# A change to a kernel

A Trainium2 kernel in raw Bass. Each change is traced through the code before it is run; then its result is given, and at the end why.

## The inputs

From the reference program:

~~~python
kernel_name = 'mk_perceiver_d1_seqx_r8_2a6f53'
~~~

The reference program's inputs, by name, type and shape:

~~~text
x: float32 [32, 64, 256]
ctx_2048: float32 [32, 1601, 256]
mask_BxS2_bk0: bool [32, 1601]
L0_attn_in_proj_w: float32 [1344, 256]
L0_attn_conv_w: float32 [768, 1, 4]
L0_attn_conv_b: float32 [768]
L0_attn_dt_bias: float32 [64]
L0_attn_A_log: float32 [64]
L0_attn_D: float32 [64]
L0_attn_norm_w: float32 [512]
L0_attn_out_proj_w: float32 [256, 512]
L0_ffn_gate_weight: float32 [32, 256]
L0_ffn_gate_up_proj: float32 [32, 192, 256]
L0_ffn_down_proj: float32 [32, 256, 96]
~~~

## The kernel

This version passes the check below. Parts that the changes do not touch are left out, as marked.

~~~python
from contextlib import ExitStack
import concourse.bass as bass
from concourse import mybir
F32 = mybir.dt.float32
I32 = mybir.dt.int32
U32 = mybir.dt.uint32
U8 = mybir.dt.uint8
ALU = mybir.AluOpType
ACT = mybir.ActivationFunctionType
AX = mybir.AxisListType
P = 128
D = 256
KD = D // P
B, SEQ, CTX = 32, 64, 1601
TOK = B * SEQ
TILES = TOK // P
TB = P // SEQ
CHUNKS = -(-CTX // P)
LAST = CHUNKS - 1
LAST_ROWS = CTX - LAST * P
INTER, STATE, HEADS, HD, TAPS = 512, 128, 64, 8, 4
CONV = INTER + 2 * STATE
CB = CONV // P
IB = INTER // P
PROJ = INTER + CONV + HEADS
LEVELS = (32, 16, 8, 4, 2, 1)
NL = len(LEVELS)
EXPERTS, TOP, EI, KEEP = 32, 8, 96, 0.8
GE = 4
GROUPS = EXPERTS // GE
GW = GE * EI
HB = GW // P
# ... lines 33 to 39 stand in the diff
        def sem(name):
            return stack.enter_context(nc.semaphore(name))
        fresh = []
        def loop_sem(name):
            fresh.append(sem(name))
            return fresh[-1]
        def start_loop_sems(eng):
            for s in fresh:
                eng.sem_inc(s, 1)
            fresh.clear()
        bank = [stack.enter_context(nc.psum_tensor(f"bank{n}", [P, 512], F32)) for n in range(8)]
        ident = sb("ident", [P, P])
        ones = sb("ones", [P, P])
        level_sum = sb("level_sum", [P, NL, P])
        level_mask = sb("level_mask", [P, NL, P])
        expert_no = sb("expert_no", [P, EXPERTS, TOP])
        minus_half = sb("minus_half", [P, TILES])
        w_in_sb = sb("w_in_sb", [P, KD, PROJ])
        w_out_sb = sb("w_out_sb", [P, IB, D])
        w_router_sb = sb("w_router_sb", [P, KD, EXPERTS])
        conv_w_sb = sb("conv_w_sb", [P, CB, TAPS])
        conv_b_sb = sb("conv_b_sb", [P, CB])
        dt_bias_sb = sb("dt_bias_sb", [P, HEADS])
        neg_a = sb("neg_a", [P, HEADS])
        half_d = sb("half_d", [P, HEADS])
        norm_sb = sb("norm_sb", [P, IB])
        x_all = sb("x_all", [P, TILES, D])
        xt_all = sb("xt_all", [P, TILES, D])
        dt_all = sb("dt_all", [P, TILES, HEADS])
        adt_all = sb("adt_all", [P, TILES, HEADS])
        comb_all = sb("comb_all", [P, TILES, EXPERTS])
        xn = sb("xn", [P, D])
        xt = sb("xt", [P, KD, P])
        stats = sb("stats", [P, 6])
        moments = sb("moments", [P, 2])
        var_eps = sb("var_eps", [P, 1])
        rstd = sb("rstd", [P, 1])
        phase = stack.enter_context(ExitStack())
        def tmp(name, shape, dt=F32):
            return phase.enter_context(nc.sbuf_tensor(name, shape, dt))
        CW = TB * D + TB * (D + 1)
        chunks = tmp("chunks", [P, 2, CHUNKS, CW])
        ctx_t_sb = [[chunks[:, p, c, 0:TB * D].rearrange("p (b k m) -> p b k m", b=TB, k=KD)
                     for c in range(CHUNKS)] for p in range(2)]
        ctx_sb = [[chunks[:, p, c, TB * D:CW].rearrange("p (b d) -> p b d", b=TB)
                   for c in range(CHUNKS)] for p in range(2)]
        mask_u8 = tmp("mask_u8", [P, CHUNKS, B], U8)
# ... lines 87 to 134 stand in the diff
        rows_ready = loop_sem("rows_ready")
# ... lines 136 to 141 stand in the diff
        ln2_stats = loop_sem("ln2_stats")
        ln2_moments = loop_sem("ln2_moments")
        ln2_var = loop_sem("ln2_var")
        ln2_rstd = loop_sem("ln2_rstd")
        ln2_normed = loop_sem("ln2_normed")
        ln2_turned = loop_sem("ln2_turned")
# ... lines 148 to 159 stand in the diff
                start_loop_sems(sp)
# ... lines 161 to 189 stand in the diff
                pool.memset(ones[:], 1.0).then_inc(ones_set, 1)
                pool.memset(minus_half[:], -0.5).then_inc(half_set, 1)
                for p in range(2):
                    for c in range(CHUNKS):
                        last = pool.memset(ctx_sb[p][c][:, :, D:D + 1], 1.0)
                last.then_inc(ones_col, 1)
                pool.wait_ge(half_set, 1)
                pool.wait_ge(ln1_step, 3)
                pool.tensor_tensor(rstd1[:], var1[:], minus_half[:], ALU.pow).then_inc(ln1_rstd, 1)
                with pool.Fori(0, TILES) as t:
                    pool.wait_ge(ln2_var, after(t + 1))
                    pool.tensor_tensor(rstd[:], var_eps[:], minus_half[:, 0:1], ALU.pow).then_inc(ln2_rstd, 1)
                    pool.wait_ge(ln2_ready, after(t + 1))
                    pool.tensor_copy(xt_all[:, t, :], xt[:].rearrange("p k m -> p (k m)")).then_inc(xt_kept, 1)
# ... lines 204 to 218 stand in the diff
                last.then_inc(ln1_step, 1)
                dve.wait_ge(ln1_step, 1)
                for t in range(TILES):
                    last = dve.bn_aggr(moments1[:, t, :], stats1[:, t, :])
                last.then_inc(ln1_step, 1)
# ... lines 224 to 406 stand in the diff
        phase = stack.enter_context(ExitStack())
        step_abs = tmp("step_abs", [P, TILES * HEADS])
        step_exp = tmp("step_exp", [P, TILES * HEADS])
        step_log = tmp("step_log", [P, TILES * HEADS])
        z_abs = sem("z_abs")
        z_exp = sem("z_exp")
        z_log = sem("z_log")
        a_exp = sem("a_exp")
        step_done = sem("step_done")
        gu_loaded = sem("gu_loaded")
        down_loaded = sem("down_loaded")
        dt_flat = dt_all[:].rearrange("p t h -> p (t h)")
        conv = tmp("conv", [P, CB, P])
        conv_tanh = tmp("conv_tanh", [P, CB, P])
        act2 = tmp("act2", [P, CB, P])
        decay = tmp("decay", [P, NL, HEADS])
# ... lines 423 to 425 left out
        own = tmp("own", [P, HEADS])
# ... lines 427 to 434 left out
        y_sum = tmp("y_sum", [P, 1])
# ... lines 436 to 512 left out
        xr_kept = sem("xr_kept")
# ... lines 514 to 516 left out
        with nc.Block() as block:
            @block.sync
            def _(sp):
                start_loop_sems(sp)
        with nc.Block() as block:
            @block.sync
            def _(sp):
                for n, e in enumerate(range(0, EXPERTS, 8)):
                    sp.dma_start(w_gu_sb[:, :, e:e + 8, :],
                                 w_gu.rearrange("(k p) e f -> p k e f", p=P)[:, :, e:e + 8, :]).then_inc(gu_loaded, 16)
                sp.dma_start(w_down_sb[:], w_down.rearrange("(n p) d -> p n d", p=P)).then_inc(down_loaded, 16)
            @block.scalar
            def _(act):
                act.activation(neg_a[:], neg_a[:], ACT.Exp).then_inc(a_exp, 1)
                act.activation(step_abs[:], dt_flat, ACT.Abs).then_inc(z_abs, 1)
                act.wait_ge(z_abs, 1)
# ... lines 533 to 538 stand in the diff
                    act.copy(xs[:].rearrange("p k m -> p (k m)"), xt_all[:, t, :]).then_inc(xs_ready, 1)
                    act.wait_ge(conv_projected, after(t + 1))
                    act.wait_ge(conv_acted, after(t))
                    for m in CONV_ORDER:
                        act.activation(conv[:, m, :], ps_conv_block(m), ACT.Identity, bias=conv_b_sb[:, m:m + 1],
                                       scale=conv_w_sb[:, m, TAPS - 1:TAPS]).then_inc(conv_first, 1)
                    act.wait_ge(decay_summed, after(t + 1))
                    act.activation(decay[:], ps_decay, ACT.Exp).then_inc(decay_ready, 1)
                    act.wait_ge(conv_step, after((t + 1) * (TAPS - 1) * CB))
                    act.activation(conv_tanh[:], conv[:], ACT.Tanh, scale=0.5).then_inc(conv_tanhed, 1)
                    act.wait_ge(gate_projected, after(t + 1))
                    act.activation(gate_tanh[:], ps_gate[:], ACT.Tanh, scale=0.5).then_inc(gate_tanhed, 1)
                    act.wait_ge(y_gated_ready, after(t + 1))
                    act.activation(y_square[:], y_gated[:], ACT.Square, accum_out=y_sum[:]).then_inc(y_summed, 1)
                    act.wait_ge(y_turned, after(t + 1))
                    act.copy(yt[:], ps_yt).then_inc(yt_ready, 1)
                    act.wait_ge(ln3_turned, after(t + 1))
                    act.copy(xr[:], ps_x3).then_inc(xr_ready, 1)
                    act.wait_ge(xr_ready, after(t + 1))
                    waited(act)
                    act.copy(xt_all[:, t, :], xr[:].rearrange("p k m -> p (k m)")).then_inc(xr_kept, 1)
                    act.wait_ge(router_step, after(t * ROUTER_STEPS + 1))
                    act.activation(r_exp[:], ps_logit, ACT.Exp, bias=r_max[:, 0:1], accum_out=r_sum[:]
                                   ).then_inc(r_exped, 1)
            @block.gpsimd
            def _(pool):
                with pool.Fori(0, TILES) as t:
                    pool.wait_ge(decay_ready, after(t + 1))
                    pool.wait_ge(xdt_ready, after(t + 1))
                    for j in range(NL - 1):
                        pool.tensor_tensor(by_head(xdec[:, j, :]), by_head(xdt[:]), spread(decay[:, j, :]),
                                           ALU.mult).then_inc(xdec_ready, 1)
# ... lines 571 to 693 left out
            def _(pe):
                pe.wait_ge(step_done, 6 + IB)
                with pe.Fori(0, TILES) as t:
# ... lines 697 to 699 left out
                    for m in range(CB):
                        for k in range(KD):
                            last = pe.matmul(ps_conv_block(m), w_in_sb[:, k, INTER + m * P:INTER + (m + 1) * P],
# ... lines 703 to 705 left out
                    for k in range(KD):
                        last = pe.matmul(ps_gate[:], xs[:, k, :], w_in_sb[:, k, 0:INTER],
# ... lines 708 to 710 left out
                    for j in range(NL):
                        last = pe.matmul(ps_decay[:, j, :], level_sum[:, j, :], adt_all[:, t, :],
# ... lines 713 to 716 left out
                    for m in range(IB):
                        last = pe.transpose(ps_x[:, m * P:(m + 1) * P], act2[:, m, :], ident[:])
# ... lines 719 to 732 left out
                    for m in range(IB):
                        last = pe.transpose(ps_yt[:, m, :], y_gated[:, m * P:(m + 1) * P], ident[:])
                    last.then_inc(y_turned, 1)
                    pe.wait_ge(yt_ready, after(t + 1))
                    for m in range(IB):
                        last = pe.matmul(ps_mix, yt[:, m, :], w_out_sb[:, m, :], start=(m == 0), stop=(m == IB - 1))
                    last.then_inc(mixed, 1)
                    pe.wait_ge(ln3_normed, after(t + 1))
                    for k in range(KD):
                        last = pe.transpose(ps_x3[:, k, :], xn[:, k * P:(k + 1) * P], ident[:])
                    last.then_inc(ln3_turned, 1)
                    pe.wait_ge(xr_ready, after(t + 1))
                    for k in range(KD):
                        last = pe.matmul(ps_logit, xr[:, k, :], w_router_sb[:, k, :], start=(k == 0), stop=(k == KD - 1))
                    last.then_inc(routed, 1)
# ... lines 748 to 750 left out
        gate = tmp("gate", [P, 2, GW])
# ... lines 752 to 754 left out
        ps_gate_e = [bank[0][:, 0:GW], bank[1][:, 0:GW]]
        ps_up_e = [bank[2][:, 0:GW], bank[3][:, 0:GW]]
        ps_ht = [bank[4][:, 0:GW], bank[5][:, 0:GW]]
        ps_y = bank[6][:, 0:D]
# ... lines 759 to 765 left out
        downed = sem("downed")
        summed = loop_sem("summed")
        added = loop_sem("added")
        stored = sem("stored")
        with nc.Block() as block:
            @block.sync
            def _(sp):
                start_loop_sems(sp)
        with nc.Block() as block:
            @block.sync
            def _(sp):
                out_v = out.rearrange("(t p) d -> t p d", p=P)
                with sp.Fori(0, TILES) as t:
                    sp.wait_ge(added, after(t + 1))
                    sp.dma_start(out_v[t], x_all[:, t, :]).then_inc(stored, 16)
# ... lines 781 to 786 stand in the diff
                    act.copy(xe[:].rearrange("p k m -> p (k m)"), xt_all[:, t, :]).then_inc(xe_ready, 1)
                    for g in range(GROUPS + 1):
                        if g < GROUPS:
                            act.wait_ge(gu_projected, after(t * GROUPS + g + 1))
                            act.activation(gate[:, g % 2, :], ps_gate_e[g % 2], ACT.Silu).then_inc(gate_silued, 1)
                        if g >= 1:
                            act.wait_ge(h_turned, after(t * GROUPS + g))
                            act.copy(ht[:, (g - 1) % 2, :], ps_ht[(g - 1) % 2]).then_inc(ht_ready, 1)
            @block.gpsimd
            def _(pool):
                with pool.Fori(0, TILES) as t:
                    for g in range(GROUPS):
                        pool.wait_ge(up_gated, after(t * GROUPS + g + 1))
                        pool.tensor_tensor(hidden[:, g % 2, :].rearrange("p (e f) -> p e f", e=GE),
                                           up_gate[:, g % 2, :].rearrange("p (e f) -> p e f", e=GE),
                                           comb_all[:, t, g * GE:(g + 1) * GE].unsqueeze(2).broadcast_to([P, GE, EI]),
                                           ALU.mult).then_inc(weighted, 1)
            @block.vector
            def _(dve):
                with dve.Fori(0, TILES) as t:
                    for g in range(GROUPS):
# ... lines 808 to 810 left out
                        dve.tensor_tensor(up_gate[:, g % 2, :], gate[:, g % 2, :], ps_up_e[g % 2], ALU.mult
                                          ).then_inc(up_gated, 1)
                    dve.wait_ge(summed, after(t + 1))
                    dve.tensor_tensor(x_all[:, t, :], ps_y, x_all[:, t, :], ALU.add).then_inc(added, 1)
            @block.tensor
            def _(pe):
                pe.wait_ge(gu_loaded, 64)
                pe.wait_ge(down_loaded, 16)
                with pe.Fori(0, TILES) as t:
                    def project(g):
# ... lines 821 to 824 left out
                        for ps, f in ((ps_gate_e, 0), (ps_up_e, EI)):
                            for k in range(KD):
                                last = pe.matmul(ps[g % 2].rearrange("p (e f) -> p e f", e=GE), xe[:, k, :],
# ... lines 828 to 830 left out
                    def turn(g):
                        pe.wait_ge(weighted, after(t * GROUPS + g + 1))
                        for m in range(HB):
                            last = pe.transpose(ps_ht[g % 2][:, m * P:(m + 1) * P],
                                                hidden[:, g % 2, m * P:(m + 1) * P], ident[:])
                        last.then_inc(h_turned, 1)
                    def down(g):
# ... lines 838 to 840 left out
                        for m in range(HB):
                            last = pe.matmul(ps_y, ht[:, g % 2, m * P:(m + 1) * P], w_down_sb[:, g * HB + m, :],
# ... lines 843 to 851 left out
def after(n):
    return n + 1
# ... lines 854 to 856 left out
def level_constants():
    import numpy as np
    at = np.arange(P)
    total = np.zeros((P, NL, P), np.float32)
    mask = np.zeros((P, NL, P), np.float32)
    for j, half in enumerate(LEVELS):
# ... lines 863 to 867 left out
        after = same & second[None, :] & (k > middle[None, :]) & (k <= tok)
        before = same & ~second[None, :] & (k > tok) & (k <= middle[None, :])
        total[:, j, :] = after | before
        mask[:, j, :] = 0.25 * (same & ~second[:, None] & second[None, :])
    return total, mask
def kernel(x, ctx_2048, mask_BxS2_bk0, L0_attn_in_proj_w, L0_attn_conv_w, L0_attn_conv_b, L0_attn_dt_bias,
           L0_attn_A_log, L0_attn_D, L0_attn_norm_w, L0_attn_out_proj_w, L0_ffn_gate_weight,
           L0_ffn_gate_up_proj, L0_ffn_down_proj):
    import numpy as np
    import concourse.bacc as bacc
    from concourse.bass_utils import run_bass_kernel_spmd
    a = np.asarray
    total, mask = level_constants()
    ctx = a(ctx_2048).reshape(TILES, TB, CTX, D)
    arrays = {
        "x": a(x).reshape(TOK, D),
        "ctx": ctx,
        "ctx_t": ctx.transpose(0, 1, 3, 2),
        "mask_t": a(mask_BxS2_bk0).T,
        "w_in": a(L0_attn_in_proj_w).T,
        "conv_w": a(L0_attn_conv_w).reshape(CONV, TAPS),
        "conv_b": a(L0_attn_conv_b).reshape(CB, P).T,
        "dt_bias": np.broadcast_to(a(L0_attn_dt_bias), (P, HEADS)),
        "a_log": np.broadcast_to(a(L0_attn_A_log), (P, HEADS)),
        "skip_d": np.broadcast_to(a(L0_attn_D), (P, HEADS)),
        "norm_w": a(L0_attn_norm_w).reshape(IB, P).T,
        "w_out": a(L0_attn_out_proj_w).T,
# ... lines 895 to 900 stand in the diff
        "c_expert": np.broadcast_to(np.arange(EXPERTS, dtype=np.float32)[None, :, None], (P, EXPERTS, TOP)),
    }
    arrays = {f"in_{k}": np.ascontiguousarray(v) for k, v in arrays.items()}
    nc = bacc.Bacc("TRN2", target_bir_lowering=False, num_devices=1)
    args = [nc.dram_tensor(k, v.shape, mybir.dt.from_np(v.dtype), kind="ExternalInput").ap()
            for k, v in arrays.items()]
    out = nc.dram_tensor("out_dram", (TOK, D), F32, kind="ExternalOutput").ap()
    build(nc, *args, out)
    r = run_bass_kernel_spmd(nc, [arrays], core_ids=[0])
    return r.results[0]["out_dram"].reshape(B, SEQ, D)
~~~

## The check

Each version is built for the chip and then run in the instruction-level simulator with its race detector on. The run must end, and the outputs must be finite and agree with the reference within bounds. A version can fail by a data race, a semaphore race, a deadlock, NaN or inf, wrong values, a read of memory that it has not written, or a refusal by the build. The simulator fills memory that was never written with NaN and refuses most reads of bytes that still belong to an earlier tile.

## Change 1, to the kernel above

~~~diff
--- before.py
+++ after.py
@@ -33,7 +33,7 @@
 EPS = 1e-5
 MASKED = 1e30
 def build(nc, x, ctx, ctx_t, mask_t, w_in, conv_w, conv_b, dt_bias, a_log, skip_d, norm_w, w_out,
-          w_router, w_gu, w_down, c_ident, c_sum, c_mask, c_expert, out):
+          w_router, w_gu, w_down, c_before, c_ident, c_sum, c_mask, c_expert, out):
     with ExitStack() as stack:
         def sb(name, shape, dt=F32):
             return stack.enter_context(nc.sbuf_tensor(name, shape, dt))
@@ -87,48 +87,58 @@
         mask_f = tmp("mask_f", [P, CHUNKS * B])
         mask_bias = tmp("mask_bias", [P, CHUNKS, B])
         count = tmp("count", [1, CHUNKS * TILES])
-        flags = tmp("flags", [1, CHUNKS * TILES], I32)
+        before_last = tmp("before_last", [1, CHUNKS, TILES])
+        any_active = tmp("any_active", [1, CHUNKS * TILES])
+        first_f = tmp("first_f", [1, TILES])
+        first_chunk = tmp("first_chunk", [1, TILES], I32)
         stats1 = tmp("stats1", [P, TILES, 6])
         moments1 = tmp("moments1", [P, TILES, 2])
         var1 = tmp("var1", [P, TILES])
         rstd1 = tmp("rstd1", [P, TILES])
+        qn = tmp("qn", [P, D])
+        qt = tmp("qt", [P, KD, P])
         col_max = tmp("col_max", [P, P])
         q_max = tmp("q_max", [P, 1])
         max_diag = tmp("max_diag", [P, P])
         max_rows = tmp("max_rows", [P, P])
-        probs = tmp("probs", [P, CHUNKS, P])
+        masked = [tmp(f"masked{p}", [P, CHUNKS, P]) for p in range(2)]
         valid = tmp("valid", [P, 1])
         denom = tmp("denom", [P, 1])
         weight = tmp("weight", [P, 1])
+        scrap = tmp("scrap", [P, 2])
         ps_qt = bank[0][:, 0:D].rearrange("p (k m) -> p k m", k=KD)
-        ps_xt = bank[0][:, D:2 * D].rearrange("p (k m) -> p k m", k=KD)
+        ps_fence_s = bank[0][:, 510:512]
         ps_s = [bank[1 + c // 4][:, (c % 4) * P:(c % 4 + 1) * P] for c in range(CHUNKS)]
         ps_o = bank[5]
+        ps_fence_o = bank[5][:, 510:512]
         ps_max = bank[6][:, 0:P]
         ps_rows = bank[6][:, P:2 * P]
-        ps_dt = bank[6][:, 2 * P:2 * P + HEADS]
-        ps_fence = bank[5][:, 510:512]
+        ps_xt = bank[7][:, 0:D].rearrange("p (k m) -> p k m", k=KD)
+        ps_dt = bank[7][:, D:D + HEADS]
         ps_count = bank[7][0:1, 0:CHUNKS * B]
         x_loaded = sem("x_loaded")
         mask_cleared = sem("mask_cleared")
         mask_loaded = sem("mask_loaded")
         const_loaded = sem("const_loaded")
+        weights_loaded = sem("weights_loaded")
         ones_set = sem("ones_set")
         half_set = sem("half_set")
-        mask_ready = sem("mask_ready")
+        mask_step = sem("mask_step")
         counted = sem("counted")
-        flags_ready = sem("flags_ready")
+        first_ready = sem("first_ready")
         ln1_step = sem("ln1_step")
         ln1_rstd = sem("ln1_rstd")
         ones_col = sem("ones_col")
         ctx_loaded = [sem("ctx_loaded0"), sem("ctx_loaded1")]
-        gathered = loop_sem("gathered")
+        wait_taken = sem("wait_taken")
         q_normed = loop_sem("q_normed")
         q_turned = loop_sem("q_turned")
         q_ready = loop_sem("q_ready")
         scored = loop_sem("scored")
         max_cleared = loop_sem("max_cleared")
+        chunk_masked = loop_sem("chunk_masked")
         chunk_maxed = loop_sem("chunk_maxed")
+        maxed = loop_sem("maxed")
         max_turned = loop_sem("max_turned")
         q_maxed = loop_sem("q_maxed")
         diag_ready = loop_sem("diag_ready")
@@ -136,6 +146,7 @@
         rows_copied = loop_sem("rows_copied")
         shifted = loop_sem("shifted")
         exped = loop_sem("exped")
+        gathered = loop_sem("gathered")
         denom_ready = loop_sem("denom_ready")
         weight_ready = loop_sem("weight_ready")
         x2_ready = loop_sem("x2_ready")
@@ -148,12 +159,31 @@
         ln2_ready = loop_sem("ln2_ready")
         xt_kept = loop_sem("xt_kept")
         dt_projected = loop_sem("dt_projected")
-        dt_biased = sem("dt_biased")
-        def active(eng, c, t):
-            return eng.value_load(flags[0:1, bass.ds(t + c * TILES, 1)], min_val=0, max_val=1)
-        wait_taken = sem("wait_taken")
+        dt_biased = loop_sem("dt_biased")
         def waited(eng):
             eng.sem_inc(wait_taken, 1)
+        def first_of(eng, t):
+            return eng.value_load(first_chunk[0:1, bass.ds(t, 1)], min_val=0, max_val=LAST)
+        def active_chunks(eng, first, work):
+            work(LAST)
+            def back(c):
+                if c >= 0:
+                    with eng.If(first <= c):
+                        work(c)
+                        back(c - 1)
+            back(LAST - 1)
+        def rows(c):
+            return P if c < LAST else LAST_ROWS
+        def in_step(eng, step, lead=0):
+            for i in range(-lead, 1):
+                step(i, i % 2)
+            with eng.Fori(0, (TILES - 2) // 2) as j:
+                for n in (1, 2):
+                    step(j * 2 + n, n % 2)
+            for i in (TILES - 1, TILES):
+                step(i, i % 2)
+        def exists(i, ahead):
+            return not isinstance(i, int) or 0 <= i + ahead < TILES
         with nc.Block() as block:
             @block.sync
             def _(sp):
@@ -161,29 +191,28 @@
         with nc.Block() as block:
             @block.sync
             def _(sp):
-                sp.dma_start(x_all[:], x.rearrange("(t p) d -> p t d", p=P)).then_inc(x_loaded, 16)
                 sp.wait_ge(mask_cleared, 1)
                 sp.dma_start(mask_u8[:, 0:LAST, :],
                              mask_t[0:LAST * P, :].rearrange("(c p) b -> p c b", p=P)).then_inc(mask_loaded, 16)
                 sp.dma_start(mask_u8[0:LAST_ROWS, LAST, :], mask_t[LAST * P:CTX, :]).then_inc(mask_loaded, 16)
-                sp.wait_ge(flags_ready, 1)
+                sp.wait_ge(first_ready, 1)
                 sp.wait_ge(ones_col, 1)
-                with sp.Fori(0, TILES // 2) as j:
+                def load_tile(t, p):
+                    def load(c):
+                        n = rows(c)
+                        sp.dma_start(ctx_t_sb[p][c][:, :, :, 0:n],
+                                     ctx_t[t].rearrange("b (k p) m -> p b k m", p=P)[:, :, :, c * P:c * P + n]
+                                     ).then_inc(ctx_loaded[p], 16)
+                        sp.dma_start(ctx_sb[p][c][0:n, :, 0:D],
+                                     ctx[t, :, c * P:c * P + n, :].rearrange("b m d -> m b d")
+                                     ).then_inc(ctx_loaded[p], 16)
+                    active_chunks(sp, first_of(sp, t), load)
+                load_tile(0, 0)
+                load_tile(1, 1)
+                with sp.Fori(1, TILES // 2) as j:
                     for p in range(2):
-                        t = j * 2 + p
-                        def load(c):
-                            n = P if c < LAST else LAST_ROWS
-                            sp.dma_start(ctx_t_sb[p][c][:, :, :, 0:n],
-                                         ctx_t[t].rearrange("b (k p) m -> p b k m", p=P)[:, :, :, c * P:c * P + n]
-                                         ).then_inc(ctx_loaded[p], 16)
-                            sp.dma_start(ctx_sb[p][c][0:n, :, 0:D],
-                                         ctx[t, :, c * P:c * P + n, :].rearrange("b m d -> m b d")
-                                         ).then_inc(ctx_loaded[p], 16)
-                        sp.wait_ge(gathered, after(t))
-                        load(LAST)
-                        for c in range(LAST):
-                            with sp.If(active(sp, c, t) > 0):
-                                load(c)
+                        sp.wait_ge(gathered, after(j * 2 + p - 1))
+                        load_tile(j * 2 + p, p)
             @block.gpsimd
             def _(pool):
                 pool.memset(mask_u8[:], 0).then_inc(mask_cleared, 1)
@@ -204,15 +233,24 @@
             @block.vector
             def _(dve):
                 dve.wait_ge(mask_loaded, 32)
-                dve.tensor_copy(mask_f[:], mask_u8[:].rearrange("p c b -> p (c b)")).then_inc(mask_ready, 1)
-                dve.wait_ge(mask_ready, 1)
+                dve.tensor_copy(mask_f[:], mask_u8[:].rearrange("p c b -> p (c b)")).then_inc(mask_step, 1)
+                dve.wait_ge(mask_step, 1)
                 dve.tensor_scalar(mask_bias[:].rearrange("p c b -> p (c b)"), mask_f[:], MASKED, MASKED,
-                                  ALU.mult, ALU.subtract).then_inc(mask_ready, 1)
+                                  ALU.mult, ALU.subtract).then_inc(mask_step, 1)
                 dve.wait_ge(counted, 1)
                 dve.tensor_reduce(count[:], ps_count.rearrange("p (n b) -> p n b", b=TB), AX.X, ALU.add
-                                  ).then_inc(mask_ready, 1)
-                dve.wait_ge(mask_ready, 3)
-                dve.tensor_scalar(flags[:], count[:], 1.0, None, ALU.min).then_inc(flags_ready, 1)
+                                  ).then_inc(mask_step, 1)
+                dve.wait_ge(mask_step, 3)
+                dve.tensor_scalar(any_active[:], count[:], 1.0, None, ALU.min).then_inc(mask_step, 1)
+                dve.wait_ge(mask_step, 4)
+                dve.wait_ge(const_loaded, 32)
+                dve.tensor_tensor(any_active[:], any_active[:], before_last[:].rearrange("p c t -> p (c t)"), ALU.mult
+                                  ).then_inc(mask_step, 1)
+                dve.wait_ge(mask_step, 5)
+                dve.tensor_reduce(first_f[:], any_active[:].rearrange("p (c t) -> p t c", t=TILES), AX.X, ALU.min
+                                  ).then_inc(mask_step, 1)
+                dve.wait_ge(mask_step, 6)
+                dve.tensor_scalar(first_chunk[:], first_f[:], float(LAST), None, ALU.add).then_inc(first_ready, 1)
                 dve.wait_ge(x_loaded, 16)
                 for t in range(TILES):
                     last = dve.bn_stats(stats1[:, t, :], x_all[:, t, :])
@@ -224,183 +262,193 @@
                 dve.wait_ge(ln1_step, 2)
                 dve.tensor_scalar(var1[:], moments1[:, :, 1], EPS, None, ALU.add).then_inc(ln1_step, 1)
                 dve.wait_ge(ln1_rstd, 1)
-                dve.wait_ge(const_loaded, 13 * 16)
+                dve.wait_ge(weights_loaded, 11 * 16)
                 n_max = dve.alloc_register("dve_chunks_maxed")
-                n_sub = dve.alloc_register("dve_chunks_shifted")
                 dve.reg_mov(n_max, 0)
-                dve.reg_mov(n_sub, 0)
-                total = TILES * CHUNKS
-                with dve.Fori(0, TILES) as t:
-                    dve.wait_ge(q_turned, after(t))
-                    dve.tensor_scalar(xn[:], x_all[:, t, :], moments1[:, t, 0:1], rstd1[:, bass.ds(t, 1)],
+                def norm_queries(t):
+                    if not (isinstance(t, int) and t == 0):
+                        dve.wait_ge(q_turned, after(t))
+                    dve.tensor_scalar(qn[:], x_all[:, t, :], moments1[:, t, 0:1], rstd1[:, bass.ds(t, 1)],
                                       ALU.subtract, ALU.mult).then_inc(q_normed, 1)
-                    dve.memset(col_max[:], -MASKED).then_inc(max_cleared, 1)
-                    dve.wait_ge(max_cleared, after(t + 1))
-                    def take_max(c):
-                        n = P if c < LAST else LAST_ROWS
-                        v = dve.snap(n_max, min_val=0, max_val=total)
-                        dve.wait_ge(chunk_maxed, after(v))
-                        for b in range(TB):
-                            cols = slice(b * SEQ, (b + 1) * SEQ)
-                            last = dve.scalar_tensor_tensor(
-                                out=col_max[0:n, cols], in0=ps_s[c][0:n, cols],
-                                scalar=mask_bias[0:n, c, bass.ds(t * TB + b, 1)], in1=col_max[0:n, cols],
-                                op0=ALU.add, op1=ALU.max)
-                        last.then_inc(chunk_maxed, 1)
-                        dve.reg_add(n_max, n_max, 1)
-                    dve.wait_ge(scored, after(t + 1))
-                    waited(dve)
-                    take_max(LAST)
-                    for c in range(LAST):
-                        with dve.If(active(dve, c, t) > 0):
-                            take_max(c)
-                    dve.wait_ge(max_turned, after(t + 1))
-                    dve.tensor_reduce(q_max[:], ps_max, AX.X, ALU.max).then_inc(q_maxed, 1)
-                    dve.wait_ge(q_maxed, after(t + 1))
-                    dve.tensor_scalar(max_diag[:], ident[:], q_max[:, 0:1], None, ALU.mult).then_inc(diag_ready, 1)
-                    dve.tensor_scalar(valid[:], q_max[:], -0.5 * MASKED, None, ALU.is_gt)
-                    dve.wait_ge(rows_copied, after(t + 1))
-                    def shift(c):
-                        n = P if c < LAST else LAST_ROWS
-                        for b in range(TB):
-                            cols = slice(b * SEQ, (b + 1) * SEQ)
-                            last = dve.scalar_tensor_tensor(
-                                out=probs[0:n, c, cols], in0=ps_s[c][0:n, cols],
-                                scalar=mask_bias[0:n, c, bass.ds(t * TB + b, 1)], in1=max_rows[0:n, cols],
-                                op0=ALU.add, op1=ALU.subtract)
-                        last.then_inc(shifted, 1)
-                    shift(LAST)
-                    for c in range(LAST):
-                        with dve.If(active(dve, c, t) > 0):
-                            shift(c)
-                    dve.wait_ge(gathered, after(t + 2))
-                    dve.reciprocal(denom[:], ps_o[:, D:D + 1]).then_inc(denom_ready, 1)
-                    dve.wait_ge(denom_ready, after(t + 1))
-                    dve.tensor_tensor(weight[:], denom[:], valid[:], ALU.mult).then_inc(weight_ready, 1)
-                    dve.wait_ge(weight_ready, after(t + 1))
-                    dve.scalar_tensor_tensor(out=x_all[:, t, :], in0=ps_o[:, 0:D], scalar=weight[:, 0:1],
-                                             in1=x_all[:, t, :], op0=ALU.mult, op1=ALU.add).then_inc(x2_ready, 1)
-                    dve.wait_ge(x2_ready, after(t + 1))
-                    waited(dve)
-                    dve.bn_stats(stats[:], x_all[:, t, :]).then_inc(ln2_stats, 1)
-                    dve.wait_ge(ln2_stats, after(t + 1))
-                    waited(dve)
-                    dve.bn_aggr(moments[:], stats[:]).then_inc(ln2_moments, 1)
-                    dve.wait_ge(ln2_moments, after(t + 1))
-                    dve.tensor_scalar(var_eps[:], moments[:, 1:2], EPS, None, ALU.add).then_inc(ln2_var, 1)
-                    dve.wait_ge(ln2_rstd, after(t + 1))
-                    dve.tensor_scalar(xn[:], x_all[:, t, :], moments[:, 0:1], rstd[:, 0:1],
-                                      ALU.subtract, ALU.mult).then_inc(ln2_normed, 1)
-                    dve.wait_ge(dt_projected, after(t + 1))
-                    dve.tensor_tensor(dt_all[:, t, :], ps_dt, dt_bias_sb[:], ALU.add).then_inc(dt_biased, 1)
+                def step(i, p):
+                    first = first_of(dve, i) if exists(i, 0) else None
+                    if exists(i, 0):
+                        def take_max(c):
+                            n = rows(c)
+                            v = dve.snap(n_max, min_val=0, max_val=TILES * CHUNKS)
+                            dve.tensor_tensor(
+                                masked[p][0:n, c, :].rearrange("p (b s) -> p b s", b=TB),
+                                ps_s[c][0:n, :].rearrange("p (b s) -> p b s", b=TB),
+                                mask_bias[0:n, c, bass.ds(i * TB, TB)].unsqueeze(2).broadcast_to([n, TB, SEQ]),
+                                ALU.add).then_inc(chunk_masked, 1)
+                            dve.wait_ge(chunk_masked, after(v + 1))
+                            dve.wait_ge(chunk_maxed, after(v))
+                            dve.tensor_tensor(col_max[0:n, :], col_max[0:n, :], masked[p][0:n, c, :], ALU.max
+                                              ).then_inc(chunk_maxed, 1)
+                            dve.reg_add(n_max, n_max, 1)
+                        if exists(i, -1):
+                            dve.wait_ge(max_turned, after(i))
+                        dve.memset(col_max[:], -MASKED).then_inc(max_cleared, 1)
+                        dve.wait_ge(max_cleared, after(i + 1))
+                        dve.wait_ge(scored, after(i + 1))
+                        waited(dve)
+                        active_chunks(dve, first, take_max)
+                        dve.memset(scrap[:, 0:1], 0.0).then_inc(maxed, 1)
+                    if exists(i, -1):
+                        t = i - 1
+                        dve.wait_ge(gathered, after(t + 1))
+                        dve.reciprocal(denom[:], ps_o[:, D:D + 1]).then_inc(denom_ready, 1)
+                        dve.wait_ge(denom_ready, after(t + 1))
+                        dve.tensor_tensor(weight[:], denom[:], valid[:], ALU.mult).then_inc(weight_ready, 1)
+                    if exists(i, 0):
+                        dve.wait_ge(max_turned, after(i + 1))
+                        dve.tensor_reduce(q_max[:], ps_max, AX.X, ALU.max).then_inc(q_maxed, 1)
+                        dve.wait_ge(q_maxed, after(i + 1))
+                        dve.tensor_scalar(max_diag[:], ident[:], q_max[:, 0:1], None, ALU.mult).then_inc(diag_ready, 1)
+                        dve.tensor_scalar(valid[:], q_max[:], -0.5 * MASKED, None, ALU.is_gt)
+                    if exists(i, -1):
+                        t = i - 1
+                        dve.wait_ge(weight_ready, after(t + 1))
+                        dve.scalar_tensor_tensor(out=x_all[:, t, :], in0=ps_o[:, 0:D], scalar=weight[:, 0:1],
+                                                 in1=x_all[:, t, :], op0=ALU.mult, op1=ALU.add).then_inc(x2_ready, 1)
+                        dve.wait_ge(x2_ready, after(t + 1))
+                        waited(dve)
+                        dve.bn_stats(stats[:], x_all[:, t, :]).then_inc(ln2_stats, 1)
+                        dve.wait_ge(ln2_stats, after(t + 1))
+                        waited(dve)
+                        dve.bn_aggr(moments[:], stats[:]).then_inc(ln2_moments, 1)
+                        dve.wait_ge(ln2_moments, after(t + 1))
+                        dve.tensor_scalar(var_eps[:], moments[:, 1:2], EPS, None, ALU.add).then_inc(ln2_var, 1)
+                    if exists(i, 1):
+                        norm_queries(i + 1)
+                    if exists(i, -1):
+                        dve.wait_ge(ln2_rstd, after(t + 1))
+                        dve.tensor_scalar(xn[:], x_all[:, t, :], moments[:, 0:1], rstd[:, 0:1],
+                                          ALU.subtract, ALU.mult).then_inc(ln2_normed, 1)
+                    if exists(i, 0):
+                        def shift(c):
+                            n = rows(c)
+                            dve.tensor_tensor(masked[p][0:n, c, :], masked[p][0:n, c, :], max_rows[0:n, :],
+                                              ALU.subtract)
+                        dve.wait_ge(rows_copied, after(i + 1))
+                        waited(dve)
+                        active_chunks(dve, first, shift)
+                        dve.memset(scrap[:, 0:1], 0.0).then_inc(shifted, 1)
+                    if exists(i, -1):
+                        dve.wait_ge(dt_projected, after(t + 1))
+                        dve.tensor_tensor(dt_all[:, t, :], ps_dt, dt_bias_sb[:], ALU.add).then_inc(dt_biased, 1)
+                in_step(dve, step, lead=1)
             @block.scalar
             def _(act):
+                act.dma_start(x_all[:], x.rearrange("(t p) d -> p t d", p=P)).then_inc(x_loaded, 16)
+                act.dma_start(before_last[:], c_before).then_inc(const_loaded, 16)
                 act.dma_start(ident[:], c_ident).then_inc(const_loaded, 16)
-                act.dma_start(level_sum[:], c_sum).then_inc(const_loaded, 16)
-                act.dma_start(level_mask[:], c_mask).then_inc(const_loaded, 16)
-                act.dma_start(expert_no[:], c_expert).then_inc(const_loaded, 16)
-                act.dma_start(w_in_sb[:], w_in.rearrange("(k p) n -> p k n", p=P)).then_inc(const_loaded, 16)
-                act.dma_start(w_out_sb[:], w_out.rearrange("(k p) n -> p k n", p=P)).then_inc(const_loaded, 16)
-                act.dma_start(w_router_sb[:], w_router.rearrange("(k p) n -> p k n", p=P)).then_inc(const_loaded, 16)
-                act.dma_start(conv_w_sb[:], conv_w.rearrange("(k p) n -> p k n", p=P)).then_inc(const_loaded, 16)
-                act.dma_start(conv_b_sb[:], conv_b).then_inc(const_loaded, 16)
-                act.dma_start(dt_bias_sb[:], dt_bias).then_inc(const_loaded, 16)
-                act.dma_start(neg_a[:], a_log).then_inc(const_loaded, 16)
-                act.dma_start(half_d[:], skip_d).then_inc(const_loaded, 16)
-                act.dma_start(norm_sb[:], norm_w).then_inc(const_loaded, 16)
-                n_exp = act.alloc_register("act_chunks_exped")
-                act.reg_mov(n_exp, 0)
-                total = TILES * CHUNKS
-                act.wait_ge(flags_ready, 1)
-                with act.Fori(0, TILES) as t:
-                    act.wait_ge(q_turned, after(t + 1))
-                    act.wait_ge(xt_kept, after(t))
-                    act.copy(xt[:], ps_qt).then_inc(q_ready, 1)
-                    act.wait_ge(rows_ready, after(t + 1))
-                    act.copy(max_rows[:], ps_rows).then_inc(rows_copied, 1)
-                    def exponent(c):
-                        n = P if c < LAST else LAST_ROWS
-                        v = act.snap(n_exp, min_val=0, max_val=total)
-                        act.wait_ge(shifted, after(v + 1))
-                        act.activation(probs[0:n, c, :], probs[0:n, c, :], ACT.Exp, scale=D ** -0.5
-                                       ).then_inc(exped, 1)
-                        act.reg_add(n_exp, n_exp, 1)
-                    exponent(LAST)
-                    for c in range(LAST):
-                        with act.If(active(act, c, t) > 0):
-                            exponent(c)
-                    act.wait_ge(ln2_turned, after(t + 1))
-                    act.copy(xt[:], ps_xt).then_inc(ln2_ready, 1)
+                act.dma_start(level_sum[:], c_sum).then_inc(weights_loaded, 16)
+                act.dma_start(level_mask[:], c_mask).then_inc(weights_loaded, 16)
+                act.dma_start(expert_no[:], c_expert).then_inc(weights_loaded, 16)
+                act.dma_start(w_in_sb[:], w_in.rearrange("(k p) n -> p k n", p=P)).then_inc(weights_loaded, 16)
+                act.dma_start(w_out_sb[:], w_out.rearrange("(k p) n -> p k n", p=P)).then_inc(weights_loaded, 16)
+                act.dma_start(w_router_sb[:], w_router.rearrange("(k p) n -> p k n", p=P)).then_inc(weights_loaded, 16)
+                act.dma_start(conv_w_sb[:], conv_w.rearrange("(k p) n -> p k n", p=P)).then_inc(weights_loaded, 16)
+                act.dma_start(conv_b_sb[:], conv_b).then_inc(weights_loaded, 16)
+                act.dma_start(dt_bias_sb[:], dt_bias).then_inc(weights_loaded, 16)
+                act.dma_start(neg_a[:], a_log).then_inc(weights_loaded, 16)
+                act.dma_start(half_d[:], skip_d).then_inc(weights_loaded, 16)
+                act.dma_start(norm_sb[:], norm_w).then_inc(weights_loaded, 16)
+                act.wait_ge(ones_set, 1)
+                act.activation(scrap[:, 1:2], ones[:, 0:1], ACT.Exp)
+                act.wait_ge(first_ready, 1)
+                def step(i, p):
+                    if exists(i, 0):
+                        act.wait_ge(rows_ready, after(i + 1))
+                        act.copy(max_rows[:], ps_rows).then_inc(rows_copied, 1)
+                    if exists(i, 1):
+                        act.wait_ge(q_turned, after(i + 2))
+                        act.copy(qt[:], ps_qt).then_inc(q_ready, 1)
+                    if exists(i, -1):
+                        act.wait_ge(ln2_turned, after(i))
+                        if exists(i, -2):
+                            act.wait_ge(xt_kept, after(i - 1))
+                        act.copy(xt[:], ps_xt).then_inc(ln2_ready, 1)
+                    if exists(i, 0):
+                        def exponent(c):
+                            n = rows(c)
+                            act.activation(masked[p][0:n, c, :], masked[p][0:n, c, :], ACT.Exp, scale=D ** -0.5)
+                        first = first_of(act, i)
+                        act.wait_ge(shifted, after(i + 1))
+                        waited(act)
+                        active_chunks(act, first, exponent)
+                        act.activation(scrap[:, 1:2], ones[:, 0:1], ACT.Exp).then_inc(exped, 1)
+                in_step(act, step, lead=1)
             @block.tensor
             def _(pe):
-                pe.wait_ge(mask_ready, 1)
+                pe.wait_ge(mask_step, 1)
                 pe.wait_ge(ones_set, 1)
                 pe.matmul(ps_count, ones[:, 0:1], mask_f[:], start=True, stop=True).then_inc(counted, 1)
-                pe.matmul(ps_fence, ones[:], ones[:, 0:2], start=True, stop=True).then_inc(gathered, 1)
-                pe.wait_ge(const_loaded, 13 * 16)
-                n_s = pe.alloc_register("pe_chunks_scored")
-                n_pv = pe.alloc_register("pe_chunks_summed")
+                pe.wait_ge(const_loaded, 32)
+                pe.wait_ge(weights_loaded, 11 * 16)
                 n_ld = [pe.alloc_register(f"pe_chunks_loaded{p}") for p in range(2)]
-                for r in (n_s, n_pv, *n_ld):
+                for r in n_ld:
                     pe.reg_mov(r, 0)
-                total = TILES * CHUNKS
-                pe.wait_ge(flags_ready, 1)
-                with pe.Fori(0, TILES // 2) as j:
-                    for p in range(2):
-                        t = j * 2 + p
-                        pe.wait_ge(q_normed, after(t + 1))
-                        for k in range(KD):
-                            last = pe.transpose(ps_qt[:, k, :], xn[:, k * P:(k + 1) * P], ident[:])
-                        last.then_inc(q_turned, 1)
-                        pe.reg_add(n_ld[p], n_ld[p], 1)
-                        for c in range(LAST):
-                            f = active(pe, c, t)
-                            pe.reg_add(n_ld[p], n_ld[p], f)
-                        pe.wait_ge(ctx_loaded[p], pe.snap(n_ld[p], min_val=0, max_val=total) * 32)
-                        pe.wait_ge(q_ready, after(t + 1))
-                        def score(c):
-                            n = P if c < LAST else LAST_ROWS
-                            for b in range(TB):
-                                for k in range(KD):
-                                    pe.matmul(ps_s[c][0:n, b * SEQ:(b + 1) * SEQ],
-                                                     ctx_t_sb[p][c][:, b, k, 0:n],
-                                                     xt[:, k, b * SEQ:(b + 1) * SEQ],
-                                                     start=(k == 0), stop=(k == KD - 1))
-                            pe.reg_add(n_s, n_s, 1)
-                        score(LAST)
-                        for c in range(LAST):
-                            with pe.If(active(pe, c, t) > 0):
-                                score(c)
-                        pe.matmul(ps_fence, ones[:], ones[:, 0:2], start=True, stop=True).then_inc(scored, 1)
-                        pe.wait_ge(chunk_maxed, after(pe.snap(n_s, min_val=0, max_val=total)))
+                pe.wait_ge(first_ready, 1)
+                def turn_queries(t):
+                    pe.wait_ge(q_normed, after(t + 1))
+                    for k in range(KD):
+                        last = pe.transpose(ps_qt[:, k, :], qn[:, k * P:(k + 1) * P], ident[:])
+                    last.then_inc(q_turned, 1)
+                def scores(t, p):
+                    def score(c):
+                        n = rows(c)
+                        for b in range(TB):
+                            for k in range(KD):
+                                pe.matmul(ps_s[c][0:n, b * SEQ:(b + 1) * SEQ], ctx_t_sb[p][c][:, b, k, 0:n],
+                                          qt[:, k, b * SEQ:(b + 1) * SEQ], start=(k == 0), stop=(k == KD - 1))
+                    first = first_of(pe, t)
+                    pe.reg_add(n_ld[p], n_ld[p], CHUNKS - first)
+                    pe.wait_ge(ctx_loaded[p], pe.snap(n_ld[p], min_val=1, max_val=TILES * CHUNKS) * 32)
+                    pe.wait_ge(q_ready, after(t + 1))
+                    active_chunks(pe, first, score)
+                    pe.matmul(ps_fence_s, ones[:], ones[:, 0:2], start=True, stop=True).then_inc(scored, 1)
+                def step(i, p):
+                    t = i - 1
+                    if exists(i, 0):
+                        pe.wait_ge(maxed, after(i + 1))
                         pe.transpose(ps_max, col_max[:], ident[:]).then_inc(max_turned, 1)
-                        pe.wait_ge(diag_ready, after(t + 1))
+                        pe.wait_ge(diag_ready, after(i + 1))
                         pe.matmul(ps_rows, ones[:], max_diag[:], start=True, stop=True).then_inc(rows_ready, 1)
-                        def gather(c):
-                            n = P if c < LAST else LAST_ROWS
-                            v = pe.snap(n_pv, min_val=0, max_val=total)
-                            pe.wait_ge(exped, after(v + 1))
-                            for b in range(TB):
-                                last = pe.matmul(ps_o[b * SEQ:(b + 1) * SEQ, 0:D + 1],
-                                                 probs[0:n, c, b * SEQ:(b + 1) * SEQ],
-                                                 ctx_sb[p][c][0:n, b, :], start=(c == LAST), stop=(c == LAST),
-                                                 skip_group_check=True)
-                            pe.reg_add(n_pv, n_pv, 1)
-                            return last
-                        gather(LAST)
-                        for c in range(LAST):
-                            with pe.If(active(pe, c, t) > 0):
-                                gather(c)
-                        pe.matmul(ps_fence, ones[:], ones[:, 0:2], start=True, stop=True).then_inc(gathered, 1)
+                    if exists(i, 1):
+                        turn_queries(i + 1)
+                    if exists(i, -1):
                         pe.wait_ge(ln2_normed, after(t + 1))
+                        if exists(i, -2):
+                            pe.wait_ge(dt_biased, after(t))
                         for k in range(KD):
                             last = pe.transpose(ps_xt[:, k, :], xn[:, k * P:(k + 1) * P], ident[:])
                         last.then_inc(ln2_turned, 1)
+                    if exists(i, 1):
+                        scores(i + 1, 1 - p)
+                    if exists(i, -1):
                         pe.wait_ge(ln2_ready, after(t + 1))
                         for k in range(KD):
                             last = pe.matmul(ps_dt, xt[:, k, :], w_in_sb[:, k, PROJ - HEADS:PROJ],
                                              start=(k == 0), stop=(k == KD - 1))
                         last.then_inc(dt_projected, 1)
+                    if exists(i, 0):
+                        def gather(c):
+                            n = rows(c)
+                            for b in range(TB):
+                                pe.matmul(ps_o[b * SEQ:(b + 1) * SEQ, 0:D + 1],
+                                          masked[p][0:n, c, b * SEQ:(b + 1) * SEQ],
+                                          ctx_sb[p][c][0:n, b, :], start=(c == LAST), stop=(c == LAST),
+                                          skip_group_check=True)
+                        first = first_of(pe, i)
+                        pe.wait_ge(exped, after(i + 1))
+                        if exists(i, -1):
+                            pe.wait_ge(x2_ready, after(i))
+                        waited(pe)
+                        active_chunks(pe, first, gather)
+                        pe.matmul(ps_fence_o, ones[:], ones[:, 0:2], start=True, stop=True).then_inc(gathered, 1)
+                in_step(pe, step, lead=1)
         phase.close()
         w_gu_sb = sb("w_gu_sb", [P, KD, EXPERTS, 2 * EI])
         w_down_sb = sb("w_down_sb", [P, GROUPS * HB, D])
@@ -533,6 +581,7 @@
                 act.activation(step_exp[:], step_abs[:], ACT.Exp, scale=-1.0).then_inc(z_exp, 1)
                 act.wait_ge(z_exp, 1)
                 act.activation(step_log[:], step_exp[:], ACT.Ln, bias=1.0).then_inc(z_log, 1)
+                act.activation(y_sum[:], ones[:, 0:1], ACT.Exp)
                 with act.Fori(0, TILES) as t:
                     act.wait_ge(gate_projected, after(t))
                     waited(act)
@@ -781,6 +830,7 @@
                 sp.wait_ge(stored, TILES * 16)
             @block.scalar
             def _(act):
+                act.activation(gate[:, 0, 0:1], ones[:, 0:1], ACT.Silu)
                 with act.Fori(0, TILES) as t:
                     act.wait_ge(gu_projected, after(t * GROUPS))
                     waited(act)
@@ -895,6 +945,7 @@
         "w_router": a(L0_ffn_gate_weight).T,
         "w_gu": a(L0_ffn_gate_up_proj).transpose(2, 0, 1),
         "w_down": a(L0_ffn_down_proj).transpose(0, 2, 1).reshape(EXPERTS * EI, D),
+        "c_before": np.broadcast_to(np.arange(-LAST, 1, dtype=np.float32)[None, :, None], (1, CHUNKS, TILES)),
         "c_ident": np.eye(P, dtype=np.float32),
         "c_sum": total,
         "c_mask": mask,
~~~

### Trace

1. Hunks in order.
 - `build` gains `c_before`.
 - Buffers: `flags` goes. `before_last`, `any_active`, `first_f`, `first_chunk`, `qn`, `qt`, two `masked` (for `probs`) and `scrap` come. `ps_xt`/`ps_dt` move to bank 7, and fences sit in banks 0 and 5.
 - Semaphores: `weights_loaded`, `mask_step`, `first_ready`, `chunk_masked`, `maxed` are new. `dt_biased` becomes a loop semaphore.
 - Helpers `first_of`, `active_chunks`, `in_step`, `exists` are new.
 - SP: x load removed, tiles loaded from the first active chunk on.
 - DVE: first chunk computed, loop software-pipelined.
 - ACT: x and `before_last` loads added, constants split over two semaphores, loop pipelined.
 - PE: loop pipelined.
 - Later phases: three table-warming activations (one into `y_sum`, one into `gate`, others into `scrap`). Host: `c_before`.

2. Constants: CHUNKS = 13, LAST = 12, LAST_ROWS = 65, TILES = 16, TB = 2.
 `c_before` holds c-12 as [1,13,16]. The count index is c*16+t, matching `"p (c t) -> p t c"`. The min of active*(c-12) is first-12, and adding 12 gives 0..12. With only chunk 12 active the min is 0 and first = 12. The values are right.

3. Is `first_chunk` ready when DVE loads it? DVE never waits `first_ready`. Its `dve.wait_ge(ln1_step, 1)` is met by the last of 16 `bn_stats`, issued after the `first_chunk` write. VectorE's queue is strict FIFO, and the semaphore of a later instruction stands for the earlier ones. SP, ACT and PE wait `first_ready`. Closed.

4. Loop indices. `in_step` runs i = -1, 0, then 7 trips of 1..14, then 15, 16. Parity agrees (n%2 with j*2+n).
 In the loop, i = 1 has `exists(i, -2)` true: PE waits `dt_biased` at after(0) = 1 and ACT waits `xt_kept` at after(0) = 1. Both are loop semaphores pre-incremented to 1, so both pass.
 At i = 15 `exists(15, 1)` is false, and at 16 only tile 15's tail runs. Closed.

5. Does the pipeline deadlock? For i = 0, DVE needs `scored` >= 2. PE's step -1 runs `turn_queries(0)` and `scores(0, 0)`, waiting on `q_normed` from DVE's step -1 and `q_ready` from ACT's step -1. `scored` then goes 1 to 2.
 PE at i = 0 waits `maxed` 2, then `diag_ready` 2, both given by DVE before `norm_queries(1)`. `exped` follows `shifted`, and `gathered` becomes 2 and releases DVE at i = 1. SP's first looped load is t = 2, waiting `gathered` at after(1) = 2. In a middle trip, i = 7, PE waits `x2_ready` at after(7) = 8, which is 1 plus tiles 0..6. No cycle.

6. PSUM. Are score banks 1–4 rewritten early? `scores(i+1)` follows `pe.wait_ge(maxed, after(i + 1))`, after every DVE score read; `shift` reads only `masked`.
 Bank 0: `turn_queries(i+1)` follows the earlier `q_ready` wait. Bank 5: gather waits `x2_ready`. Bank 6: ACT's `rows_copied` precedes DVE's next `maxed`. Bank 7: `dt_biased` is waited before `ps_xt` is rewritten, and `ln2_ready` before `ps_dt`. Closed.

7. SBUF reuse. `masked[p]` returns at i+2, after DVE waited `gathered` for tile i at i+1. `qt` is rewritten after `q_turned`, which follows the earlier scores on PE, and MATMULs complete in order. `max_rows` is rewritten after `rows_ready`, behind the preceding `shift`. `scrap` columns 0 and 1 have separate writers.

8. Space: residents 69,360 bytes, first-phase temporaries 130,632 (`chunks` 106,704 and `masked` 13,312 included). The total of 199,992 is below about 212,800. Closed.

9. DMA counts on ACT. `const_loaded` takes `before_last` and `ident`: 32, and both waits ask for 32.
 `weights_loaded` takes level_sum, level_mask, expert_no, w_in, w_out, w_router, conv_w, conv_b, dt_bias, neg_a, half_d, norm: 12 loads, 192 in all. The old wait of 13*16 covered these 12 plus `ident`, which confirms the count. The new waits are `dve.wait_ge(weights_loaded, 11 * 16)` and `pe.wait_ge(weights_loaded, 11 * 16)`, that is 176.

10. Is 176 enough through queue order? The Trainium skill's DMA page says completion is not FIFO per issuing engine, and that two DMAs in flight on one semaphore let later completions fill an earlier one's count. All 12 are issued with no wait between them. So 176 can be met by different sets of increments, for instance everything except `w_in_sb`, which PE reads in `ps_dt`, or `dt_bias_sb`, which DVE reads.
 Every other shared DMA count printed here waits for all that is in flight: `const_loaded` 32 of 32, `mask_loaded` 32 of 32, `gu_loaded` 64 of 64, `stored` 256 of 256, `ctx_loaded` 32 per chunk with the next load held by `gathered`.

11. Does anything later wait for the twelfth? `weights_loaded` is a new name, so lines outside the diff cannot hold it, and the diff shows only those two waits. Even if loads finished in order, `norm_sb` would have no wait before its use in the second phase; the reading lines are left out. That would be an unordered read after the ambiguous wait, hence a data race as the second candidate.

12. The warming activations read `ones`. ACT waits `ones_set` in the first phase, and later phases come after it. `y_sum` and `gate` column 0 are rewritten on the same engine before use, after its waits on `y_gated_ready` and `gu_projected`, which rest on ACT copies issued after the warming activations. No further fault.

13. Ranking: the ambiguous wait on `weights_loaded` is met at the start of the DVE and PE loops, on every schedule. The unguarded weights come after it as data races. Values would probably be right in time, so only the race detector objects. The forecast is a semaphore race: 176 asked of 12 concurrent increments of 16.

Verdict before the run: it fails with a semaphore race (chance of passing: 6 in 100).

### Result

The version failed with a semaphore race.

~~~text
SemaphoreRace: PE (I-2546) waits for semaphore $104 weights_loaded >= 176, which can be met by Activation (I-2177) (incremented it to 16), Activation (I-2178) (incremented it to 32), Activation (I-2179) (incremented it to 48), Activation (I-2180) (incremented it to 64), Activation (I-2181) (incremented it to 80), Activation (I-2182) (incremented it to 96), Activation (I-2183) (incremented it to 112), Activation (I-2184) (incremented it to 128), Activation (I-2185) (incremented it to 144), Activation (I-2186) (incremented it to 160), Activation (I-2187) (incremented it to 176) and also by Activation (I-2178) (incremented it to 32), Activation (I-2179) (incremented it to 48), Activation (I-2180) (incremented it to 64), Activation (I-2181) (incremented it to 80), Activation (I-2182) (incremented it to 96), Activation (I-2183) (incremented it to 112), Activation (I-2184) (incremented it to 1
~~~

## Why change 1 failed

Another version passed the same check. Against the failing version:

~~~diff
--- before.py
+++ after.py
@@ -91,6 +91,7 @@
         any_active = tmp("any_active", [1, CHUNKS * TILES])
         first_f = tmp("first_f", [1, TILES])
         first_chunk = tmp("first_chunk", [1, TILES], I32)
+        n_active = tmp("n_active", [1, TILES], I32)
         stats1 = tmp("stats1", [P, TILES, 6])
         moments1 = tmp("moments1", [P, TILES, 2])
         var1 = tmp("var1", [P, TILES])
@@ -250,6 +251,7 @@
                 dve.tensor_reduce(first_f[:], any_active[:].rearrange("p (c t) -> p t c", t=TILES), AX.X, ALU.min
                                   ).then_inc(mask_step, 1)
                 dve.wait_ge(mask_step, 6)
+                dve.tensor_scalar(n_active[:], first_f[:], -1.0, 1.0, ALU.mult, ALU.add)
                 dve.tensor_scalar(first_chunk[:], first_f[:], float(LAST), None, ALU.add).then_inc(first_ready, 1)
                 dve.wait_ge(x_loaded, 16)
                 for t in range(TILES):
@@ -262,7 +264,7 @@
                 dve.wait_ge(ln1_step, 2)
                 dve.tensor_scalar(var1[:], moments1[:, :, 1], EPS, None, ALU.add).then_inc(ln1_step, 1)
                 dve.wait_ge(ln1_rstd, 1)
-                dve.wait_ge(weights_loaded, 11 * 16)
+                dve.wait_ge(weights_loaded, 12 * 16)
                 n_max = dve.alloc_register("dve_chunks_maxed")
                 dve.reg_mov(n_max, 0)
                 def norm_queries(t):
@@ -386,7 +388,7 @@
                 pe.wait_ge(ones_set, 1)
                 pe.matmul(ps_count, ones[:, 0:1], mask_f[:], start=True, stop=True).then_inc(counted, 1)
                 pe.wait_ge(const_loaded, 32)
-                pe.wait_ge(weights_loaded, 11 * 16)
+                pe.wait_ge(weights_loaded, 12 * 16)
                 n_ld = [pe.alloc_register(f"pe_chunks_loaded{p}") for p in range(2)]
                 for r in n_ld:
                     pe.reg_mov(r, 0)
@@ -404,7 +406,8 @@
                                 pe.matmul(ps_s[c][0:n, b * SEQ:(b + 1) * SEQ], ctx_t_sb[p][c][:, b, k, 0:n],
                                           qt[:, k, b * SEQ:(b + 1) * SEQ], start=(k == 0), stop=(k == KD - 1))
                     first = first_of(pe, t)
-                    pe.reg_add(n_ld[p], n_ld[p], CHUNKS - first)
+                    pe.reg_add(n_ld[p], n_ld[p],
+                               pe.value_load(n_active[0:1, bass.ds(t, 1)], min_val=1, max_val=CHUNKS))
                     pe.wait_ge(ctx_loaded[p], pe.snap(n_ld[p], min_val=1, max_val=TILES * CHUNKS) * 32)
                     pe.wait_ge(q_ready, after(t + 1))
                     active_chunks(pe, first, score)
~~~

`weights_loaded` is incremented by twelve loads issued back to back by the Activation queue, from `level_sum` to `norm_sb`, each `.then_inc(weights_loaded, 16)`: 192 in all. `pe.wait_ge(weights_loaded, 11 * 16)` asks for 176, so any eleven of the twelve can meet it. The message lists one such set, starting at I-2177 and ending with I-2187, and a second starting at I-2178. It names only PE's wait; DVE's `dve.wait_ge(weights_loaded, 11 * 16)` has the same defect, likely reported the same way.

The rule is in the message (a wait that different increments can meet) and in the Trainium skill's DMA page: completion is not FIFO per issuing engine, so a count below the total of the loads in flight together does not say which transfer has landed. The earlier kernel was protected by waiting 13 * 16 for thirteen loads on `const_loaded`.

The repair's two `12 * 16` lines cure it: only all twelve can meet 192. The `n_active` lines compute 1 - `first_f`, which is 13 minus the first chunk, the same count as `CHUNKS - first`, and do not bear on this message.

On a chip, PE could read `w_in_sb`, or DVE `dt_bias_sb`, before its bytes land. The skill page makes that a real hazard; not run on hardware.

The trace in hindsight. The forecast was right. Steps 9 and 10 decided it: 12 * 16 = 192 against 176, with no ordering among the twelve completions. The counts of 69,360 and 130,632 bytes, of 32 and 64 semaphore increments and of 13 loads hold.

Step 1 is false in "Later phases: three table-warming activations": the later phases add two, into `y_sum` and `gate`; the `scrap` ones are in the first phase. Step 6's "`shift` reads only `masked`" leaves out `max_rows`, which `shift` also reads; its point about the score banks stands. Step 13's "only the race detector objects" agrees with the message shown; its "probably be right in time" was a guess that the run does not test.

Step 11's unguarded `norm_sb` read rested on left-out lines; the passing version's wait of 192 covers that load.

To carry over. When loads are moved between semaphores, recount the increments on each one and check that every wait counts each increment on it that is ordered neither after the wait nor after the increments that the wait counts; a smaller count can be met by more than one subset.
